# A change to a kernel

A Trainium2 kernel in Tile for eight cores. Each change is traced through the code before it is run; then its result is given, and at the end why.

## The inputs

From the reference program:

~~~python
kernel_name = 'mk_decoder_preln_d1_seqx_r8_529eca'
~~~

The reference program's inputs, by name, type and shape, before any split over the cores:

~~~text
x: bfloat16 [4, 256, 128]
ctx_1024: bfloat16 [4, 1601, 128]
L0_attn_w_attn: bfloat16 [384, 128]
L0_attn_b_attn: bfloat16 [384]
L0_attn_w_proj: bfloat16 [128, 128]
L0_attn_b_proj: bfloat16 [128]
L0_xattn_Wq: bfloat16 [128, 128]
L0_xattn_bq: bfloat16 [128]
L0_xattn_Wk: bfloat16 [128, 128]
L0_xattn_bk: bfloat16 [128]
L0_xattn_Wv: bfloat16 [128, 128]
L0_xattn_bv: bfloat16 [128]
L0_xattn_Wo: bfloat16 [128, 128]
L0_xattn_bo: bfloat16 [128]
L0_ffn_router_w: bfloat16 [128, 8]
L0_ffn_router_b: bfloat16 [8]
L0_ffn_routed_w1: bfloat16 [8, 128, 64]
L0_ffn_routed_w3: bfloat16 [8, 128, 64]
L0_ffn_routed_w2: bfloat16 [8, 64, 128]
L0_ffn_shared_w1: bfloat16 [2, 128, 64]
L0_ffn_shared_w3: bfloat16 [2, 128, 64]
L0_ffn_shared_w2: bfloat16 [2, 64, 128]
~~~

## The kernel

This version passes the check below.

~~~python
import numpy as np
import ml_dtypes
import concourse.bass as bass
from concourse import mybir
BF = mybir.dt.bfloat16
F32 = mybir.dt.float32
ALU = mybir.AluOpType
ACTF = mybir.ActivationFunctionType
AX = mybir.AxisListType
D = 128
H = 16
HD = 8
NCTX = 1601
NKT = 13
EPS = 1e-5
MASKED = -1.0e30
FAR = -3.3e38
TAKEN = -3.0e38
PADV = -2.0e38
KEEP = 50
ISQ = 1.0 / float(np.sqrt(8.0))
N0, N1, N2, NC_ = 24, 40, 64, 104
NROWS = (N0, N1, N2)
def input_shard_spec():
    return {
        "x": (("core_a", "core_b"), None, None),
        "ctx_1024": (("core_a", "core_b"), None, None),
    }
def _const_tables():
    a = np.zeros((8, 128, 256 + 4 * NC_), np.float32)
    b = np.zeros((8, 128, 256 + 128 + 256 + 256), np.float32)
    t = np.arange(128)[:, None]
    j = np.arange(128)[None, :]
    for pid in range(8):
        par = pid % 2
        r = np.arange(64)
        tok = 2 * r + par
        strict = ((j < t) & (j > 0)).astype(np.float32)
        sel = (t == tok[None, :]).astype(np.float32)
        lneg = -(t < tok[None, :]).astype(np.float32)
        z40, z64 = np.zeros((128, 40)), np.zeros((128, 64))
        sel_b = np.concatenate([sel, z40], 1)
        l_b = np.concatenate([lneg, z40], 1)
        l_a = np.concatenate([z64 - 1, lneg[:, 24:]], 1)
        sel_a = np.concatenate([z64, sel[:, 24:]], 1)
        a[pid] = np.concatenate([np.eye(128), strict, sel_b, l_b, l_a, sel_a], 1)
        first = np.ones((128, 128)) * (j > 0)
        smask1 = np.concatenate([first, (j < t).astype(np.float32)], 1)
        cz = (j > tok[:, None])
        eye = (j == tok[:, None])
        def rows(m):
            o = np.zeros((128, m.shape[1]), np.float32)
            o[: m.shape[0]] = m
            return o
        pen0 = rows(cz[:24] * MASKED)
        pen = rows(np.concatenate([
            np.concatenate([np.zeros((64, 128)), cz * FAR], 1),
            np.concatenate([cz[24:] * FAR, np.full((40, 128), FAR)], 1)], 0))
        ney = rows(np.concatenate([
            np.concatenate([np.ones((64, 128)), 1 - eye], 1),
            np.concatenate([1 - eye[24:], np.ones((40, 128))], 1)], 0) * MASKED)
        b[pid] = np.concatenate([smask1, pen0, pen, ney], 1)
    return a.astype(ml_dtypes.bfloat16), b.astype(ml_dtypes.bfloat16)
def kernel(tc, ins, outs):
    nc = tc.nc
    V, S, G, T, SP = nc.vector, nc.scalar, nc.gpsimd, nc.tensor, nc.sync
    out = outs[0]
    ta, tb = _const_tables()
    dca = nc.inline_tensor(ta, name="cst_a")
    dcb = nc.inline_tensor(tb, name="cst_b")
    from contextlib import ExitStack
    es = ExitStack()
    cp = es.enter_context(tc.sbuf_pool(name="cp", bufs=1))
    wk = es.enter_context(tc.sbuf_pool(name="wk", bufs=2))
    pb = es.enter_context(tc.sbuf_pool(name="pb", bufs=4))
    psc = es.enter_context(tc.psum_pool(name="psc", bufs=2))
    pso = es.enter_context(tc.psum_pool(name="pso", bufs=1))
    psx = es.enter_context(tc.psum_pool(name="psx", bufs=1))
    pss = es.enter_context(tc.psum_pool(name="pss", bufs=2))
    pools = {"c": (psc, 2), "o": (pso, 1), "x": (psx, 1), "s": (pss, 1)}
    def bc(ap, shape):
        return ap.to_broadcast(shape)
    def ps(tag, dt=F32):
        pool, banks = pools[tag]
        return pool.tile([128, banks * (512 if dt == F32 else 1024)], dt, name=f"ps_{tag}", tag=f"ps_{tag}")
    hmask = cp.tile([128, H], F32, name="hmask")
    G.memset(hmask[:], ISQ)
    G.affine_select(out=hmask[:], in_=hmask[:], pattern=[[-HD, H]], compare_op=ALU.is_ge, fill=0.0, base=0, channel_multiplier=1)
    G.affine_select(out=hmask[:], in_=hmask[:], pattern=[[HD, H]], compare_op=ALU.is_ge, fill=0.0, base=HD - 1, channel_multiplier=-1)
    hm = {}
    for r in (4, 2):
        t = cp.tile([128, H // r, r], F32, name=f"hmx{r}")
        G.tensor_copy(t[:], hmask[:].rearrange("p (a r) -> p a r", r=r))
        o = cp.tile([128, r], F32, name=f"hm{r}")
        hm[r] = (t, o)
    mhalf = cp.tile([128, 2], F32, name="mhalf")
    G.memset(mhalf[:], -0.5)
    epsc = cp.tile([128, 1], F32, name="epsc")
    V.memset(epsc[:], EPS)
    junk = cp.tile([128, 512], BF, name="junk")
    V.memset(junk[:], 0.0)
    brow = cp.tile([128, 7, D], BF, name="brow")
    V.memset(brow[:], 0.0)
    rrow = cp.tile([128, 8], BF, name="rrow")
    V.memset(rrow[:], 0.0)
    ones = cp.tile([128, 128], BF, name="ones")
    V.memset(ones[:], 1.0)
    S.preload_act_table_set("natural_log_exp_and_others")
    x_sb = cp.tile([128, 2, D], BF, name="x_sb")
    SP.dma_start(out=x_sb[:], in_=ins["x"][0].rearrange("(t p) d -> p t d", p=128))
    wa = cp.tile([128, 3, D], BF, name="wa")
    S.dma_start(out=wa[:], in_=ins["L0_attn_w_attn"].rearrange("(c p) i -> p c i", p=128))
    pid = SP.partition_id()
    ca = cp.tile([128, 256 + 4 * NC_], BF, name="ca")
    SP.dma_start(out=ca[:], in_=dca[bass.ds(pid, 1), :, :].rearrange("o p f -> (o p) f"))
    ident, smask0 = ca[:, 0:128], ca[:, 128:256]
    selb, lb, la, sela = (ca[:, 256 + i * NC_:256 + (i + 1) * NC_] for i in range(4))
    sel = selb[:, 0:64]
    S.dma_start(out=brow[0:1, 0:3, :], in_=ins["L0_attn_b_attn"].rearrange("(o c d) -> o c d", o=1, c=3))
    ctxm = cp.tile([128, 12, D], BF, name="ctxm")
    SP.dma_start(out=ctxm[:], in_=ins["ctx_1024"][0, 0:1536, :].rearrange("(p k) d -> p k d", k=12))
    ctxr = cp.tile([65, D], BF, name="ctxr")
    S.dma_start(out=ctxr[:], in_=ins["ctx_1024"][0, 1536:1601, :])
    wx = cp.tile([128, 5, D], BF, name="wx")
    SP.dma_start(out=wx[:, 0, :], in_=ins["L0_xattn_Wk"][:, :])
    SP.dma_start(out=wx[:, 1, :], in_=ins["L0_xattn_Wv"][:, :])
    cb = cp.tile([128, 896], BF, name="cb")
    SP.dma_start(out=cb[:], in_=dcb[bass.ds(pid, 1), :, :].rearrange("o p f -> (o p) f"))
    smask1, pen0, pen, ney = cb[:, 0:256], cb[:, 256:384], cb[:, 384:640], cb[:, 640:896]
    SP.dma_start(out=wx[:, 2, :], in_=ins["L0_attn_w_proj"][:, :])
    SP.dma_start(out=wx[:, 3, :], in_=ins["L0_xattn_Wq"][:, :])
    SP.dma_start(out=wx[:, 4, :], in_=ins["L0_xattn_Wo"][:, :])
    for k, nm in ((3, "L0_xattn_bq"), (4, "L0_xattn_bk"), (5, "L0_xattn_bv"), (6, "L0_xattn_bo")):
        G.dma_start(out=brow[0:1, k, :], in_=ins[nm].rearrange("(o d) -> o d", o=1))
    prow = cp.tile([128, D], BF, name="prow")
    G.memset(prow[:], 0.0)
    G.dma_start(out=prow[0:1, :], in_=ins["L0_attn_b_proj"].rearrange("(o d) -> o d", o=1))
    G.dma_start(out=rrow[0:1, :], in_=ins["L0_ffn_router_b"].rearrange("(o d) -> o d", o=1))
    va = cp.tile([128, 2, H, 9], BF, name="va")
    G.memset(va[:, :, :, 8:9], 1.0)
    vc = cp.tile([128, NKT, 8, 17], BF, name="vc")
    G.memset(vc[:, :, :, 16:17], 1.0)
    work = cp.tile([128, 264], F32, name="work")
    G.memset(work[:, 256:264], PADV)
    mkc = cp.tile([128, 256], BF, name="mkc")
    G.memset(mkc[:], 0.0)
    rw = cp.tile([128, 8], BF, name="rw")
    G.dma_start(out=rw[:], in_=ins["L0_ffn_router_w"][:, :])
    w1 = cp.tile([128, 10, 64], BF, name="w1")
    w3 = cp.tile([128, 10, 64], BF, name="w3")
    w2 = cp.tile([128, 5, D], BF, name="w2")
    SP.dma_start(out=w1[:, 0:8, :], in_=ins["L0_ffn_routed_w1"].rearrange("e d h -> d e h"))
    SP.dma_start(out=w1[:, 8:10, :], in_=ins["L0_ffn_shared_w1"].rearrange("e d h -> d e h"))
    SP.dma_start(out=w3[:, 0:8, :], in_=ins["L0_ffn_routed_w3"].rearrange("e d h -> d e h"))
    SP.dma_start(out=w3[:, 8:10, :], in_=ins["L0_ffn_shared_w3"].rearrange("e d h -> d e h"))
    SP.dma_start(out=w2[:, 0:4, :], in_=ins["L0_ffn_routed_w2"].rearrange("e h d -> (e h) d").rearrange("(a q) d -> q a d", q=128))
    SP.dma_start(out=w2[:, 4, :], in_=ins["L0_ffn_shared_w2"].rearrange("e h d -> (e h) d"))
    identf = cp.tile([128, 128], F32, name="identf")
    def ln_stats(srcs, n, pool=False):
        k = len(srcs)
        st = wk.tile([128, k, 6], F32, name="ln_st", tag="ln_st")
        mv = wk.tile([128, k, 2], F32, name="ln_mv", tag="ln_mv")
        for t, s in enumerate(srcs):
            V.bn_stats(st[:n, t, :], s)
            V.bn_aggr(mv[:n, t, :], st[:n, t, :])
        rs = wk.tile([128, k], F32, name="ln_rs", tag="ln_rs")
        if pool:
            G.tensor_scalar(rs[:n], mv[:n, :, 1], EPS, None, ALU.add)
            G.tensor_tensor(rs[:n], rs[:n], mhalf[:n, 0:k], ALU.pow)
        else:
            S.activation(rs[:n], mv[:n, :, 1], ACTF.Ln, bias=epsc[:n], scale=1.0)
            S.activation(rs[:n], rs[:n], ACTF.Exp, scale=-0.5)
        return mv, rs
    def layernorm(src, n, name, pool=False):
        mv, rs = ln_stats([src], n, pool)
        xn = wk.tile([128, D], BF, name=name, tag="xn")
        V.tensor_scalar(xn[:n], src, mv[:n, 0, 0:1], rs[:n, 0:1], ALU.subtract, ALU.mult)
        return xn
    def self_pv(po, ptile, n, kt, first, last):
        for h in range(H):
            mm = T.matmul(po[:n, h * 9:(h + 1) * 9], lhsT=ptile[:, h, 0:n], rhs=va[:, kt, h, :],
                          start=(first and h == 0), stop=last, skip_group_check=True)
        return mm
    E = mybir.EngineType
    with tc.manual_schedule(engines={E.PE, E.DVE, E.Activation}):
        pj = ps("c")
        for _ in range(8):
            T.matmul(pj[:, 0:512], lhsT=junk[:, 0:128], rhs=junk[:], start=True, stop=True)
        mv, rs = ln_stats([x_sb[:, 0, :], x_sb[:, 1, :]], 128)
        xn1 = cp.tile([128, 2, D], BF, name="xn1")
        for t in range(2):
            V.tensor_scalar(xn1[:, t, :], x_sb[:, t, :], mv[:, t, 0:1], rs[:, t:t + 1], ALU.subtract, ALU.mult)
        pt = ps("c", BF)
        for c in range(3):
            T.transpose(pt[:, c * 128:(c + 1) * 128], wa[:, c, :], ident)
        waT = cp.tile([128, 3, D], BF, name="waT")
        S.copy(waT[:].rearrange("p a b -> p (a b)"), pt[:, 0:384])
        bcf = cp.tile([128, 6], F32, name="bcf")
        pbc = ps("s")
        for c in range(3):
            T.matmul(pbc[:, c:c + 1], lhsT=brow[:, c, :], rhs=ones[:, 0:1], start=True, stop=True)
        S.copy(bcf[:, 0:3], pbc[:, 0:3])
        pt = ps("x", BF)
        for t in range(2):
            T.transpose(pt[:, t * 128:(t + 1) * 128], xn1[:, t, :], ident)
        xnT = cp.tile([128, 256], BF, name="xnT")
        V.tensor_copy(xnT[:], pt[:, 0:256])
        po = ps("s")
        for t in range(2):
            T.matmul(po[:, t * 64:(t + 1) * 64], lhsT=xn1[:, t, :], rhs=sel, start=True, stop=True)
        xnTo = cp.tile([128, 128], BF, name="xnTo")
        S.copy(xnTo[:], po[:, 0:128])
        pk = ps("o")
        T.matmul(pk[:, 0:256], lhsT=waT[:, 1, :], rhs=xnT[:], start=True, stop=True)
        pq = ps("x")
        T.matmul(pq[0:8, 0:256], lhsT=waT[:, 0, 0:8], rhs=xnT[:], start=True, stop=True)
        pqo = ps("s")
        T.matmul(pqo[:, 0:128], lhsT=waT[:, 0, :], rhs=xnTo[:], start=True, stop=True)
        for _ in range(2):
            T.matmul(pj[:, 0:512], lhsT=junk[:, 0:128], rhs=junk[:], start=True, stop=True)
        kT = cp.tile([128, 256], BF, name="kT")
        S.activation(kT[:], pk[:, 0:256], ACTF.Identity, bias=bcf[:, 1:2], scale=1.0)
        q0T = cp.tile([8, 256], BF, name="q0T")
        V.tensor_scalar(q0T[:], pq[0:8, 0:256], bcf[0:8, 0:1], ISQ, ALU.add, ALU.mult)
        def build_bd(bd, src_ps, bias, n):
            V.scalar_tensor_tensor(
                bd, bc(src_ps.unsqueeze(1), [128, H, n]), bias,
                bc(hmask[:].unsqueeze(2), [128, H, n]), ALU.add, ALU.mult)
        bd0 = cp.tile([128, H, N0], BF, name="bd0")
        build_bd(bd0[:], pqo[:, 0:N0], bcf[:, 0:1], N0)
        psr = ps("s")
        T.matmul(psr[:, 0:128], lhsT=q0T[:, 0:128], rhs=kT[0:8, 0:128], start=True, stop=True)
        psr_last = T.matmul(psr[:, 128:384], lhsT=q0T[:, 128:256], rhs=kT[0:8, :], start=True, stop=True)
        for _ in range(2):
            T.matmul(pj[:, 0:512], lhsT=junk[:, 0:128], rhs=junk[:], start=True, stop=True)
        s0 = cp.tile([128, 128], BF, name="s0")
        V.scalar_tensor_tensor(s0[:], psr[:, 0:128], 0.0, smask0, ALU.max, ALU.mult)
        s1 = cp.tile([128, 256], BF, name="s1")
        V.scalar_tensor_tensor(s1[:], psr[:, 128:384], 0.0, smask1, ALU.max, ALU.mult)
        pf = ps("c")
        T.matmul(pf[:NC_, 0:128], lhsT=la, rhs=s0[:], start=True, stop=False)
        T.matmul(pf[:NC_, 0:128], lhsT=lb, rhs=s1[:, 0:128], start=False, stop=True)
        T.matmul(pf[:NC_, 128:256], lhsT=lb, rhs=s1[:, 128:256], start=True, stop=True)
        V.tensor_tensor(work[:NC_, 0:256], pf[:NC_, 0:256], pen[:NC_, :], ALU.add)
        psf0 = cp.tile([128, H, N0], BF, name="psf0")
        sc0 = ps("s")
        sc0o = sc0[:, 0:H * N0]
        T.matmul(sc0o, lhsT=kT[:, 0:128], rhs=bd0[:], start=True, stop=False)
        T.matmul(sc0o, lhsT=pen0, rhs=bc(ident[:, 0:N0].unsqueeze(1), [128, H, N0]), start=False, stop=False)
        sc0_last = T.matmul(sc0o, lhsT=s0[:], rhs=bc(lb[:, 0:N0].unsqueeze(1), [128, H, N0]), start=False, stop=True)
        S.activation(psf0[:].rearrange("p h i -> p (h i)"), sc0o, ACTF.Exp)
        pv = ps("c")
        for t in range(2):
            T.matmul(pv[:, t * 128:(t + 1) * 128], lhsT=xnT[:, t * 128:(t + 1) * 128], rhs=waT[:, 2, :], start=True, stop=True)
        S.copy(va[:, :, :, 0:8], pv[:, 0:256].rearrange("p (t a b) -> p t a b", t=2, a=H))
        wxT = cp.tile([128, 5, D], BF, name="wxT")
        pt = ps("x", BF)
        for c in range(5):
            T.transpose(pt[:, c * 128:(c + 1) * 128], wx[:, c, :], ident)
        S.copy(wxT[:].rearrange("p a b -> p (a b)"), pt[:, 0:640])
        po_first = ps("o")
        pv0_last = self_pv(po_first, psf0, N0, 0, True, True)
    with tc.issue_after(pv0_last.ins):
        pbc = ps("x")
        for c in range(3):
            T.matmul(pbc[:, c:c + 1], lhsT=brow[:, 3 + c, :], rhs=ones[:, 0:1], start=True, stop=True)
        S.copy(bcf[:, 3:6], pbc[:, 0:3])
    qoT = cp.tile([128, 128], F32, name="qoT")
    V.tensor_scalar(qoT[:], pqo[:, 0:128], bcf[:, 0:1], None, ALU.add)
    bdc = cp.tile([128, H, NC_], BF, name="bdc")
    for a, b, n in ((0, 64, N2), (64, 24, N1)):
        G.tensor_tensor(bdc[:, :, a:a + n], bc(qoT[:, b:b + n].unsqueeze(1), [128, H, n]),
                        bc(hmask[:].unsqueeze(2), [128, H, n]), ALU.mult)
    G.tensor_copy(identf[:], ident)
    for r in (4, 2):
        t, o = hm[r]
        V.tensor_reduce(o[:], t[:].rearrange("p a r -> p r a"), AX.X, ALU.max)
        V.tensor_scalar(o[:], o[:], 0.0, None, ALU.is_gt)
    WkT, WvT, WpT, WqT, WoT = (wxT[:, c, :] for c in range(5))
    def attn_pv(po, ptile, n, vv, first, last, rows=128):
        r = 4 if n <= 32 else 2
        wv = (r // 2) * 17
        for q in range(16 // r):
            m = 128 if q * r * n + 128 <= 16 * n else r * n
            T.matmul(po[:m, q * wv:(q + 1) * wv], lhsT=ptile[:rows, q * r * n:q * r * n + m],
                     rhs=vv[:rows, q * (r // 2):(q + 1) * (r // 2), :].rearrange("p a b -> p (a b)"),
                     start=(first and q == 0), stop=last, skip_group_check=True)
    def attn_out(po, n, bv, wT, row, extras, tag, early=False):
        def residual():
            px = ps("s" if early else tag)
            T.matmul(px[:n, 0:D], lhsT=ones[:, 0:n], rhs=row, start=True, stop=False)
            for l, rh in extras:
                T.matmul(px[:n, 0:D], lhsT=l, rhs=rh, start=False, stop=False)
            return px
        if early:
            px = residual()
        r = 4 if n <= 32 else 2
        rn = r * n
        pr = po[:, 0:136].rearrange("p (a b) -> p a b", b=17)
        rc = wk.tile([128, 8], F32, name="rc", tag="rc" + tag)
        V.reciprocal(rc[:rn], pr[:rn, :, 16])
        y = wk.tile([128, 8, 16], BF, name="y", tag="y" + tag)
        V.tensor_tensor(y[:rn], pr[:rn, :, 0:16], bc(rc[:rn].unsqueeze(2), [rn, 8, 16]), ALU.mult)
        pt = ps(tag, BF)
        T.transpose(pt[:, 0:rn], y[:rn].rearrange("p a b -> p (a b)"), ident[:rn, :rn])
        ym = wk.tile([128, r, n], BF, name="ym", tag="ym" + tag)
        V.scalar_tensor_tensor(ym[:], pt[:, 0:rn].rearrange("p (r n) -> p r n", r=r), bv,
                               bc(hm[r][1][:].unsqueeze(2), [128, r, n]), ALU.add, ALU.mult)
        if not early:
            px = residual()
        for m in range(r):
            T.matmul(px[:n, 0:D], lhsT=ym[:, m, :], rhs=wT, start=False, stop=(m == r - 1))
        return px
    def self_out(po, n, extras, name, ta, tb):
        pr = po[:, 0:144].rearrange("p (a b) -> p a b", b=9)
        rc = wk.tile([128, H], F32, name="rcs", tag="rcs")
        V.reciprocal(rc[:n], pr[:n, :, 8])
        y = wk.tile([128, H, 8], BF, name="ys", tag="ys")
        V.tensor_tensor(y[:n], pr[:n, :, 0:8], bc(rc[:n].unsqueeze(2), [n, H, 8]), ALU.mult)
        pt = ps(ta, BF)
        T.transpose(pt[:, 0:n], y[:n].rearrange("p a b -> p (a b)"), ident[:n, :n])
        yt = wk.tile([128, n], BF, name="yt", tag="yt")
        V.tensor_scalar(yt[:], pt[:, 0:n], bcf[:, 2:3], None, ALU.add)
        px = ps(tb)
        T.matmul(px[:n, 0:D], lhsT=ones[:, 0:n], rhs=prow[:], start=True, stop=False)
        for l, rh in extras:
            T.matmul(px[:n, 0:D], lhsT=l, rhs=rh, start=False, stop=False)
        T.matmul(px[:n, 0:D], lhsT=yt[:], rhs=WpT, start=False, stop=True)
        xn = layernorm(px[:n, 0:D], n, "xn2")
        x1 = cp.tile([128, D], F32, name=name)
        S.copy(x1[:n], px[:n, 0:D])
        pt = ps(ta, BF)
        T.transpose(pt[:, 0:n], xn[:n], ident[:n, :n])
        xt = wk.tile([128, n], BF, name="xt2", tag="xt2")
        V.tensor_copy(xt[:, 0:n], pt[:, 0:n])
        pq = ps(tb)
        T.matmul(pq[:, 0:n], lhsT=WqT, rhs=xt[:, 0:n], start=True, stop=True)
        return x1, pq
    def self_attn_first():
        n = N0
        x1, pq = self_out(po_first, n, [(sel[:, 0:n], x_sb[:, 0, :])], "x1_0", "x", "o")
        bdx = cp.tile([128, H, n], BF, name="bdx0")
        qx0 = cp.tile([128, N0], F32, name="qx0")
        S.activation(qx0[:], pq[:, 0:n], ACTF.Identity, bias=bcf[:, 3:4], scale=1.0)
        G.tensor_tensor(bdx[:], bc(qx0[:].unsqueeze(1), [128, H, n]), bc(hmask[:].unsqueeze(2), [128, H, n]), ALU.mult)
        return x1, bdx
    def prune():
        n = NC_
        for r in range((KEEP + 7) // 8):
            mx = wk.tile([128, 8], F32, name="mx", tag="mx")
            V.max(mx[:n], work[:n])
            left = KEEP - 8 * r
            if left < 8:
                V.memset(mx[:n, left:8], PADV)
            V.match_replace(work[:n], mx[:n], work[:n], TAKEN)
        V.scalar_tensor_tensor(mkc[:n, :], work[:n, 0:256], TAKEN, ney[:n, :], ALU.not_equal, ALU.mult)
    def self_attn_rest():
        p0 = pb.tile([128, H, NC_], BF, name="psc0", tag="psc0", bufs=1)
        p1 = pb.tile([128, H, N2], BF, name="psc1", tag="psc1", bufs=1)
        def b3(ap, hb, n):
            return bc(ap.unsqueeze(1), [128, hb, n])
        for u in range(4):
            sc = ps("s")
            h0 = u * 4
            o = sc[:, 0:4 * NC_]
            T.matmul(o, lhsT=s0[:], rhs=b3(la, 4, NC_), start=True, stop=False)
            T.matmul(o, lhsT=s1[:, 0:128], rhs=b3(lb, 4, NC_), start=False, stop=False)
            T.matmul(o, lhsT=kT[:, 0:128], rhs=bdc[:, h0:h0 + 4, :], start=False, stop=False)
            T.matmul(o, lhsT=mkc[:, 0:128], rhs=b3(ident[:, 0:NC_], 4, NC_), start=False, stop=True)
            S.activation(p0[:, h0:h0 + 4, :].rearrange("p h i -> p (h i)"), o, ACTF.Exp)
        for u in range(2):
            sc = ps("s")
            h0 = u * 8
            o = sc[:, 0:512]
            T.matmul(o, lhsT=s1[:, 128:256], rhs=b3(lb[:, 0:N2], 8, N2), start=True, stop=False)
            T.matmul(o, lhsT=kT[:, 128:256], rhs=bdc[:, h0:h0 + 8, 0:N2], start=False, stop=False)
            T.matmul(o, lhsT=mkc[:, 128:256], rhs=b3(ident[:, 0:N2], 8, N2), start=False, stop=True)
            S.activation(p1[:, h0:h0 + 8, :].rearrange("p h i -> p (h i)"), o, ACTF.Exp)
        po = ps("x")
        self_pv(po, p0, NC_, 0, True, False)
        self_pv(po, p1, N2, 1, False, True)
        x1, pq = self_out(po, NC_, [(selb, x_sb[:, 1, :]), (sela, x_sb[:, 0, :])], "x1_c", "s", "s")
        bdx2 = cp.tile([128, H, N2], BF, name="bdx2")
        bdx1 = cp.tile([128, H, N1], BF, name="bdx1")
        build_bd(bdx2[:], pq[:, 0:N2], bcf[:, 3:4], N2)
        build_bd(bdx1[:], pq[:, N2:NC_], bcf[:, 3:4], N1)
        return x1, bdx2, bdx1
    ctxT = cp.tile([128, NKT * 128], BF, name="ctxT")
    kcT = cp.tile([128, NKT * 128], BF, name="kcT")
    def ctx_prep():
        pt = ps("c", BF)
        for k in range(NKT):
            o = k * 128
            if k < 12:
                T.transpose(pt[:, o:o + 128], ctxm[:, k, :], ident)
            else:
                T.transpose(pt[:, o:o + 65], ctxr[:], ident[0:65, 0:65])
        S.copy(ctxT[:, 0:1024], pt[:, 0:1024])
        S.copy(ctxT[:, 1024:NCTX], pt[:, 1024:NCTX])
        for a, b in ((0, 512), (512, 1024), (1024, NCTX)):
            pk = ps("c")
            for c in range(a, b, 512):
                e = min(c + 512, b)
                T.matmul(pk[:, c - a:e - a], lhsT=WkT, rhs=ctxT[:, c:e], start=True, stop=True)
            S.activation(kcT[:, a:b], pk[:, 0:b - a], ACTF.Identity, bias=bcf[:, 4:5], scale=1.0)
        for tl in (range(0, 4), range(4, 8), range(8, 12), range(12, 13)):
            pv = ps("c")
            m = 128 if tl[0] < 12 else 65
            for i, k in enumerate(tl):
                T.matmul(pv[:m, i * 128:(i + 1) * 128], lhsT=ctxT[:, k * 128:k * 128 + m], rhs=WvT, start=True, stop=True)
            S.copy(vc[:m, tl[0]:tl[-1] + 1, :, 0:16], pv[:m, 0:len(tl) * 128].rearrange("p (t a b) -> p t a b", t=len(tl), a=8))
    def cross_attn(gi, bd):
        n = NROWS[gi]
        hb = 16 if n <= 32 else 8
        nb = 16 // hb
        upt = 2 // nb
        w = hb * n
        po = ps("o")
        pend = []
        def flush(keep):
            while len(pend) > keep:
                kt, p, rows = pend.pop(0)
                attn_pv(po, p, n, vc[:, kt], kt == 0, kt == NKT - 1, rows)
        for k0 in range(0, NKT, upt):
            kk = list(range(k0, min(k0 + upt, NKT)))
            rows = 128 if kk[0] < 12 else 65
            sc = ps("c")
            for i, k in enumerate(kk):
                for b in range(nb):
                    o = (i * nb + b) * 512
                    T.matmul(sc[:rows, o:o + w], lhsT=kcT[:, k * 128:k * 128 + rows],
                             rhs=bd[:, b * hb:(b + 1) * hb, :], start=True, stop=True)
            p = pb.tile([128, upt, 16 * n], BF, name=f"px{gi}", tag=f"px{gi}")
            m = len(kk) * nb
            S.activation(p[:rows, 0:len(kk), :].rearrange("p u (b w) -> p (u b) w", w=w),
                         sc[:rows].rearrange("p (b w) -> p b w", w=512)[:, 0:m, 0:w], ACTF.Exp)
            flush(upt)
            for i, k in enumerate(kk):
                pend.append((k, p[:, i, :], rows))
        flush(0)
        return po
    def cross_out(gi, po, x1, k, k0, tag):
        n = NROWS[gi]
        px = attn_out(po, n, bcf[:, 5:6], WoT, brow[:, 6, :], [(identf[:k, k0:k0 + n], x1[:k])], tag, gi == 1)
        return px
    mine = cp.tile([64, 3, D], BF, name="mine")
    G.memset(mine[:], 0.0)
    def moe(gi, px):
        n = NROWS[gi]
        tail = gi == 1
        tag = "c" if tail else "x"
        xn = layernorm(px[:n, 0:D], n, "xn3", not tail)
        pt = ps(tag, BF)
        T.transpose(pt[:, 0:n], xn[:n], ident[:n, :n])
        xt = wk.tile([128, n], BF, name="xt3", tag="xt3")
        V.tensor_copy(xt[:, 0:n], pt[:, 0:n])
        x2 = cp.tile([128, D], F32, name=f"x2_{gi}")
        V.tensor_copy(x2[:n], px[:n, 0:D])
        pl = ps("o" if tail else "x")
        T.matmul(pl[:n, 0:8], lhsT=ones[:, 0:n], rhs=rrow[:], start=True, stop=False)
        T.matmul(pl[:n, 0:8], lhsT=xt[:, 0:n], rhs=rw[:], start=False, stop=True)
        mx = wk.tile([128, 8], F32, name="rmx", tag="rmx")
        lg = wk.tile([128, 16], F32, name="lg", tag="lg")
        if tail:
            V.max(mx[:n], pl[:n, 0:8])
            V.tensor_scalar(lg[:n, 0:8], pl[:n, 0:8], mx[:n, 0:1], None, ALU.subtract)
            V.memset(mx[:n, 2:8], PADV)
            V.match_replace(lg[:n, 8:16], mx[:n], pl[:n, 0:8], TAKEN)
        else:
            raw = wk.tile([128, 8], F32, name="raw", tag="raw")
            V.tensor_copy(raw[:n], pl[:n, 0:8])
            V.max(mx[:n], raw[:n])
            V.tensor_scalar(lg[:n, 0:8], raw[:n], mx[:n, 0:1], None, ALU.subtract)
            V.memset(mx[:n, 2:8], PADV)
            V.match_replace(lg[:n, 8:16], mx[:n], raw[:n], TAKEN)
        ge = wk.tile([128, 8], F32, name="rge", tag="rge")
        S.activation(ge[:n], lg[:n, 0:8], ACTF.Exp)
        gs = wk.tile([128, 1], F32, name="rgs", tag="rgs")
        V.scalar_tensor_tensor(ge[:n], lg[:n, 8:16], TAKEN, ge[:n], ALU.is_equal, ALU.mult, accum_out=gs[:n])
        V.reciprocal(gs[:n], gs[:n])
        gt = wk.tile([128, 8, 64], BF, name="rgt", tag="rgt")
        if tail:
            S.activation(gt[:n], bc(ge[:n].unsqueeze(2), [n, 8, 64]), ACTF.Copy, scale=gs[:n])
        else:
            G.tensor_scalar(gt[:n], bc(ge[:n].unsqueeze(2), [n, 8, 64]), gs[:n], None, ALU.mult)
        pa, pb_ = ps("s"), ps("s")
        w = 5 * n
        p1, p3 = pa[:, 0:w], pb_[:, 0:w]
        for a in range(5):
            T.matmul(p1[:, a * n:(a + 1) * n], lhsT=w1[:, 2 * a:2 * a + 2, :].rearrange("p a b -> p (a b)"), rhs=xt[:, 0:n], start=True, stop=True)
        for a in range(5):
            T.matmul(p3[:, a * n:(a + 1) * n], lhsT=w3[:, 2 * a:2 * a + 2, :].rearrange("p a b -> p (a b)"), rhs=xt[:, 0:n], start=True, stop=True)
        th = wk.tile([128, w], F32, name="th", tag="th")
        sl = wk.tile([128, w], F32, name="sl", tag="sl")
        hh = wk.tile([128, w], BF, name="hh", tag="hh")
        if tail:
            S.activation(th[:], p1, ACTF.Tanh, scale=0.5)
            V.scalar_tensor_tensor(sl[:], th[:], 1.0, p1, ALU.add, ALU.mult)
            V.scalar_tensor_tensor(hh[:], sl[:], 0.5, p3, ALU.mult, ALU.mult)
        else:
            S.activation(th[:], p1, ACTF.Exp, scale=-1.0)
            V.tensor_scalar(th[:], th[:], 1.0, None, ALU.add)
            V.reciprocal(th[:], th[:])
            V.tensor_tensor(sl[:], th[:], p1, ALU.mult)
            V.tensor_tensor(hh[:], sl[:], p3, ALU.mult)
        pg = ps(tag)
        for a in range(4):
            T.matmul(pg[:, a * n:(a + 1) * n], lhsT=gt[:n, 2 * a:2 * a + 2, :].rearrange("p a b -> p (a b)"), rhs=ident[:n, 0:n], start=True, stop=True)
        V.tensor_tensor(hh[:, 0:4 * n], hh[:, 0:4 * n], pg[:, 0:4 * n], ALU.mult)
        py = ps(tag)
        for i, a in enumerate((4, 0, 1, 2, 3)):
            T.matmul(py[:n, 0:D], lhsT=hh[:, a * n:(a + 1) * n], rhs=w2[:, a, :], start=(i == 0), stop=(i == 4))
        V.tensor_tensor(mine[:n, gi, :], py[:n, 0:D], x2[:n], ALU.add)
    prune()
    x1a, bdx0 = self_attn_first()
    with tc.issue_after(pv0_last.ins):
        ctx_prep()
    with tc.issue_after(pv0_last.ins):
        x1c, bdx2, bdx1 = self_attn_rest()
    po0 = cross_attn(0, bdx0)
    px0 = cross_out(0, po0, x1a, N0, 0, "x")
    moe(0, px0)
    po2 = cross_attn(2, bdx2)
    px2 = cross_out(2, po2, x1c, N2, 0, "x")
    moe(2, px2)
    po1 = cross_attn(1, bdx1)
    px1 = cross_out(1, po1, x1c, NC_, N2, "c")
    moe(1, px1)
    every = cp.tile([64, 3, 8, D], BF, name="every")
    with tc.collective(replica_groups=[list(range(8))], shared_outs=[every[:]], sems=1) as cc:
        (recv,) = cc.sems
        cc.remote_dma_broadcast_einops(every[:], mine[:], remote_sem=recv, repeat="R p g f -> S p g R f")
        cc.wait_inc(recv, 16, acquire=[every[:]])
    ov = out[:, :, :].rearrange("b (r two) d -> r b (two d)", two=2)
    engs = [SP, S, SP]
    for gi, r0 in ((0, 0), (1, 24), (2, 64)):
        n = NROWS[gi]
        engs[gi].dma_start(out=ov[r0:r0 + n], in_=every[:n, gi, :, :].rearrange("p (b two) d -> p b (two d)", two=2))
    es.close()
~~~

## The check

Each version is built for the chip and then run in the instruction-level simulator with its race detector on. The run must end, and the outputs must be finite and agree with the reference within bounds. A version can fail by a data race, a semaphore race, a deadlock, NaN or inf, wrong values, a read of memory that it has not written, or a refusal by the build. The simulator fills memory that was never written with NaN and refuses most reads of bytes that still belong to an earlier tile. Tile gives a tile its slot at its first write; tiles of one tag take their slots in the order in which the code first writes them, while other ready work may be reordered; a deadlock over slots is found when the kernel is built. The race detector takes semaphore waits and drains, with what follows from them, as order. Queue order serves between TensorE's matmuls and transposes, except in the row-tile case below; on another engine it does not order a compute instruction's write after an earlier compute instruction's read, whatever the distance. It also counts as data races, when nothing orders them, two engines on one PSUM bank and 32-partition quadrant, reads included; two matmuls from different row tiles of one tiling mode into one bank and quadrant; and two Pool instructions in which different Q7 cores both read or both write the same 16 partitions, the cores being counted from each operand's start partition. A wait on an engine's compute instruction covers its earlier compute instructions. Most reads of SBUF or PSUM bytes last written under another tensor's name are refused, padding included.

## Change 1, to the kernel above

~~~diff
--- before.py
+++ after.py
@@ -285,32 +285,6 @@
             T.matmul(po[:m, q * wv:(q + 1) * wv], lhsT=ptile[:rows, q * r * n:q * r * n + m],
                      rhs=vv[:rows, q * (r // 2):(q + 1) * (r // 2), :].rearrange("p a b -> p (a b)"),
                      start=(first and q == 0), stop=last, skip_group_check=True)
-    def attn_out(po, n, bv, wT, row, extras, tag, early=False):
-        def residual():
-            px = ps("s" if early else tag)
-            T.matmul(px[:n, 0:D], lhsT=ones[:, 0:n], rhs=row, start=True, stop=False)
-            for l, rh in extras:
-                T.matmul(px[:n, 0:D], lhsT=l, rhs=rh, start=False, stop=False)
-            return px
-        if early:
-            px = residual()
-        r = 4 if n <= 32 else 2
-        rn = r * n
-        pr = po[:, 0:136].rearrange("p (a b) -> p a b", b=17)
-        rc = wk.tile([128, 8], F32, name="rc", tag="rc" + tag)
-        V.reciprocal(rc[:rn], pr[:rn, :, 16])
-        y = wk.tile([128, 8, 16], BF, name="y", tag="y" + tag)
-        V.tensor_tensor(y[:rn], pr[:rn, :, 0:16], bc(rc[:rn].unsqueeze(2), [rn, 8, 16]), ALU.mult)
-        pt = ps(tag, BF)
-        T.transpose(pt[:, 0:rn], y[:rn].rearrange("p a b -> p (a b)"), ident[:rn, :rn])
-        ym = wk.tile([128, r, n], BF, name="ym", tag="ym" + tag)
-        V.scalar_tensor_tensor(ym[:], pt[:, 0:rn].rearrange("p (r n) -> p r n", r=r), bv,
-                               bc(hm[r][1][:].unsqueeze(2), [128, r, n]), ALU.add, ALU.mult)
-        if not early:
-            px = residual()
-        for m in range(r):
-            T.matmul(px[:n, 0:D], lhsT=ym[:, m, :], rhs=wT, start=False, stop=(m == r - 1))
-        return px
     def self_out(po, n, extras, name, ta, tb):
         pr = po[:, 0:144].rearrange("p (a b) -> p a b", b=9)
         rc = wk.tile([128, H], F32, name="rcs", tag="rcs")
@@ -439,75 +413,89 @@
                 pend.append((k, p[:, i, :], rows))
         flush(0)
         return po
-    def cross_out(gi, po, x1, k, k0, tag):
-        n = NROWS[gi]
-        px = attn_out(po, n, bcf[:, 5:6], WoT, brow[:, 6, :], [(identf[:k, k0:k0 + n], x1[:k])], tag, gi == 1)
-        return px
     mine = cp.tile([64, 3, D], BF, name="mine")
     G.memset(mine[:], 0.0)
-    def moe(gi, px):
+    def finish(gi, po, x1, k, k0, tags):
+        tp, tx, tl, t1, t3, tg, ty = tags
         n = NROWS[gi]
         tail = gi == 1
-        tag = "c" if tail else "x"
-        xn = layernorm(px[:n, 0:D], n, "xn3", not tail)
-        pt = ps(tag, BF)
+        r = 4 if n <= 32 else 2
+        rn = r * n
+        px = ps(tx)
+        T.matmul(px[:n, 0:D], lhsT=ones[:, 0:n], rhs=brow[:, 6, :], start=True, stop=False)
+        T.matmul(px[:n, 0:D], lhsT=identf[:k, k0:k0 + n], rhs=x1[:k], start=False, stop=False)
+        pr = po[:, 0:136].rearrange("p (a b) -> p a b", b=17)
+        rc = wk.tile([128, 8], F32, name="rc", tag="rc")
+        V.reciprocal(rc[:rn], pr[:rn, :, 16])
+        y = wk.tile([128, 8, 16], BF, name="y", tag="y")
+        V.tensor_tensor(y[:rn], pr[:rn, :, 0:16], bc(rc[:rn].unsqueeze(2), [rn, 8, 16]), ALU.mult)
+        yield
+        pt = ps(tp, BF)
+        T.transpose(pt[:, 0:rn], y[:rn].rearrange("p a b -> p (a b)"), ident[:rn, :rn])
+        ym = wk.tile([128, r, n], BF, name="ym", tag="ym")
+        V.scalar_tensor_tensor(ym[:], pt[:, 0:rn].rearrange("p (r n) -> p r n", r=r), bcf[:, 5:6],
+                               bc(hm[r][1][:].unsqueeze(2), [128, r, n]), ALU.add, ALU.mult)
+        yield
+        for m in range(r):
+            T.matmul(px[:n, 0:D], lhsT=ym[:, m, :], rhs=WoT, start=False, stop=(m == r - 1))
+        mv, rs = ln_stats([px[:n, 0:D]], n, not tail)
+        yield
+        if not tail:
+            yield
+        xn = wk.tile([128, D], BF, name="xn3", tag="xn")
+        V.tensor_scalar(xn[:n], px[:n, 0:D], mv[:n, 0, 0:1], rs[:n, 0:1], ALU.subtract, ALU.mult)
+        x2 = cp.tile([128, D], F32, name=f"x2_{gi}")
+        V.tensor_copy(x2[:n], px[:n, 0:D])
+        if not tail:
+            yield
+        pt = ps(tp, BF)
         T.transpose(pt[:, 0:n], xn[:n], ident[:n, :n])
         xt = wk.tile([128, n], BF, name="xt3", tag="xt3")
         V.tensor_copy(xt[:, 0:n], pt[:, 0:n])
-        x2 = cp.tile([128, D], F32, name=f"x2_{gi}")
-        V.tensor_copy(x2[:n], px[:n, 0:D])
-        pl = ps("o" if tail else "x")
+        yield
+        pl = ps(tl)
         T.matmul(pl[:n, 0:8], lhsT=ones[:, 0:n], rhs=rrow[:], start=True, stop=False)
         T.matmul(pl[:n, 0:8], lhsT=xt[:, 0:n], rhs=rw[:], start=False, stop=True)
-        mx = wk.tile([128, 8], F32, name="rmx", tag="rmx")
-        lg = wk.tile([128, 16], F32, name="lg", tag="lg")
-        if tail:
-            V.max(mx[:n], pl[:n, 0:8])
-            V.tensor_scalar(lg[:n, 0:8], pl[:n, 0:8], mx[:n, 0:1], None, ALU.subtract)
-            V.memset(mx[:n, 2:8], PADV)
-            V.match_replace(lg[:n, 8:16], mx[:n], pl[:n, 0:8], TAKEN)
-        else:
-            raw = wk.tile([128, 8], F32, name="raw", tag="raw")
-            V.tensor_copy(raw[:n], pl[:n, 0:8])
-            V.max(mx[:n], raw[:n])
-            V.tensor_scalar(lg[:n, 0:8], raw[:n], mx[:n, 0:1], None, ALU.subtract)
-            V.memset(mx[:n, 2:8], PADV)
-            V.match_replace(lg[:n, 8:16], mx[:n], raw[:n], TAKEN)
-        ge = wk.tile([128, 8], F32, name="rge", tag="rge")
-        S.activation(ge[:n], lg[:n, 0:8], ACTF.Exp)
-        gs = wk.tile([128, 1], F32, name="rgs", tag="rgs")
-        V.scalar_tensor_tensor(ge[:n], lg[:n, 8:16], TAKEN, ge[:n], ALU.is_equal, ALU.mult, accum_out=gs[:n])
-        V.reciprocal(gs[:n], gs[:n])
-        gt = wk.tile([128, 8, 64], BF, name="rgt", tag="rgt")
-        if tail:
-            S.activation(gt[:n], bc(ge[:n].unsqueeze(2), [n, 8, 64]), ACTF.Copy, scale=gs[:n])
-        else:
-            G.tensor_scalar(gt[:n], bc(ge[:n].unsqueeze(2), [n, 8, 64]), gs[:n], None, ALU.mult)
-        pa, pb_ = ps("s"), ps("s")
         w = 5 * n
-        p1, p3 = pa[:, 0:w], pb_[:, 0:w]
+        p1 = ps(t1)
+        p3 = ps(t3)
         for a in range(5):
             T.matmul(p1[:, a * n:(a + 1) * n], lhsT=w1[:, 2 * a:2 * a + 2, :].rearrange("p a b -> p (a b)"), rhs=xt[:, 0:n], start=True, stop=True)
         for a in range(5):
             T.matmul(p3[:, a * n:(a + 1) * n], lhsT=w3[:, 2 * a:2 * a + 2, :].rearrange("p a b -> p (a b)"), rhs=xt[:, 0:n], start=True, stop=True)
+        mx = wk.tile([128, 8], F32, name="rmx", tag="rmx")
+        lg = wk.tile([128, 16], F32, name="lg", tag="lg")
+        V.max(mx[:n], pl[:n, 0:8])
+        V.tensor_scalar(lg[:n, 0:8], pl[:n, 0:8], mx[:n, 0:1], None, ALU.subtract)
+        V.memset(mx[:n, 2:8], PADV)
+        V.match_replace(lg[:n, 8:16], mx[:n], pl[:n, 0:8], TAKEN)
+        ge = wk.tile([128, 8], F32, name="rge", tag="rge")
+        gs = wk.tile([128, 1], F32, name="rgs", tag="rgs")
+        gt = wk.tile([128, 8, 64], BF, name="rgt", tag="rgt")
         th = wk.tile([128, w], F32, name="th", tag="th")
         sl = wk.tile([128, w], F32, name="sl", tag="sl")
         hh = wk.tile([128, w], BF, name="hh", tag="hh")
+        S.activation(ge[:n], lg[:n, 0:8], ACTF.Exp)
+        V.scalar_tensor_tensor(ge[:n], lg[:n, 8:16], TAKEN, ge[:n], ALU.is_equal, ALU.mult, accum_out=gs[:n])
+        V.reciprocal(gs[:n], gs[:n])
+        S.activation(th[:], p1[:, 0:w], ACTF.Tanh, scale=0.5)
+        geb = bc(ge[:n].unsqueeze(2), [n, 8, 64])
         if tail:
-            S.activation(th[:], p1, ACTF.Tanh, scale=0.5)
-            V.scalar_tensor_tensor(sl[:], th[:], 1.0, p1, ALU.add, ALU.mult)
-            V.scalar_tensor_tensor(hh[:], sl[:], 0.5, p3, ALU.mult, ALU.mult)
+            S.activation(gt[:n], geb, ACTF.Copy, scale=gs[:n])
         else:
-            S.activation(th[:], p1, ACTF.Exp, scale=-1.0)
-            V.tensor_scalar(th[:], th[:], 1.0, None, ALU.add)
-            V.reciprocal(th[:], th[:])
-            V.tensor_tensor(sl[:], th[:], p1, ALU.mult)
-            V.tensor_tensor(hh[:], sl[:], p3, ALU.mult)
-        pg = ps(tag)
+            G.tensor_scalar(gt[:n], geb, gs[:n], None, ALU.mult)
+        V.scalar_tensor_tensor(sl[:], th[:], 1.0, p1[:, 0:w], ALU.add, ALU.mult)
+        V.scalar_tensor_tensor(hh[:], sl[:], 0.5, p3[:, 0:w], ALU.mult, ALU.mult)
+        yield
+        if not tail:
+            yield
+            yield
+        pg = ps(tg)
         for a in range(4):
             T.matmul(pg[:, a * n:(a + 1) * n], lhsT=gt[:n, 2 * a:2 * a + 2, :].rearrange("p a b -> p (a b)"), rhs=ident[:n, 0:n], start=True, stop=True)
         V.tensor_tensor(hh[:, 0:4 * n], hh[:, 0:4 * n], pg[:, 0:4 * n], ALU.mult)
-        py = ps(tag)
+        yield
+        py = ps(ty)
         for i, a in enumerate((4, 0, 1, 2, 3)):
             T.matmul(py[:n, 0:D], lhsT=hh[:, a * n:(a + 1) * n], rhs=w2[:, a, :], start=(i == 0), stop=(i == 4))
         V.tensor_tensor(mine[:n, gi, :], py[:n, 0:D], x2[:n], ALU.add)
@@ -518,14 +506,44 @@
     with tc.issue_after(pv0_last.ins):
         x1c, bdx2, bdx1 = self_attn_rest()
     po0 = cross_attn(0, bdx0)
-    px0 = cross_out(0, po0, x1a, N0, 0, "x")
-    moe(0, px0)
-    po2 = cross_attn(2, bdx2)
-    px2 = cross_out(2, po2, x1c, N2, 0, "x")
-    moe(2, px2)
-    po1 = cross_attn(1, bdx1)
-    px1 = cross_out(1, po1, x1c, NC_, N2, "c")
-    moe(1, px1)
+    with tc.manual_schedule(engines={E.PE, E.DVE, E.Activation}):
+        S.preload_act_table_set("exp_and_others")
+        side = [finish(0, po0, x1a, N0, 0, ("s", "x", "x", "s", "s", "x", "x"))]
+        next(side[0])
+        pend = []
+        po = {2: ps("o")}
+        def flush():
+            gi, kt, p, rows = pend.pop(0)
+            attn_pv(po[gi], p, NROWS[gi], vc[:, kt], kt == 0, kt == NKT - 1, rows)
+            if gi == 2 and kt == NKT - 1:
+                side.append(finish(2, po[2], x1c, N2, 0, ("s", "x", "x", "s", "o", "x", "x")))
+                next(side[-1])
+        for gi, bd in ((2, bdx2), (1, bdx1)):
+            n = NROWS[gi]
+            w = 8 * n
+            for kt in range(NKT):
+                rows = 128 if kt < 12 else 65
+                sc = ps("c")
+                for b in range(2):
+                    T.matmul(sc[:rows, b * 512:b * 512 + w], lhsT=kcT[:, kt * 128:kt * 128 + rows],
+                             rhs=bd[:, b * 8:(b + 1) * 8, :], start=True, stop=True)
+                p = pb.tile([128, H * n], BF, name=f"px{gi}", tag=f"px{gi}")
+                S.activation(p[:rows].rearrange("p (b w) -> p b w", w=w),
+                             sc[:rows].rearrange("p (b w) -> p b w", w=512)[:, :, 0:w], ACTF.Exp)
+                for g in list(side):
+                    if next(g, "end") == "end":
+                        side.remove(g)
+                if pend:
+                    if gi == 1 and kt == 1:
+                        po[1] = ps("s")
+                    flush()
+                pend.append((gi, kt, p, rows))
+        flush()
+        side.append(finish(1, po[1], x1c, NC_, N2, ("c", "o", "s", "c", "c", "x", "x")))
+        while side:
+            for g in list(side):
+                if next(g, "end") == "end":
+                    side.remove(g)
     every = cp.tile([64, 3, 8, D], BF, name="every")
     with tc.collective(replica_groups=[list(range(8))], shared_outs=[every[:]], sems=1) as cc:
         (recv,) = cc.sems
~~~

### Trace

1. The diff, hunk by hunk.
 - `attn_out` is removed. It took tags `rcx`/`rcc`, `yx`/`yc` and `ymx`/`ymc`.
 - `cross_out` and `moe` are replaced by a generator `finish`, with PSUM tags given as `(tp, tx, tl, t1, t3, tg, ty)`. `rc`, `y` and `ym` become single tags. `raw` disappears, and SiLU uses Tanh for every group.
 - The eight calls after `po0` become a second `tc.manual_schedule` on PE, DVE and Activation. It has a table preload, inline score loops for groups 2 and 1, `po[2]` in `o`, `po[1]` in `s`, and interleaved generators.

2. Removed names. `cross_out`, `moe` and `attn_out` have no remaining caller. `cross_attn` stays for group 0, with its own local `pend` and `flush`. The outer `flush` reads `pend`, `po` and `side` from `kernel`, all bound before its first call. `po` becomes a dict only after `po0` is returned, and the helpers that take `po` have it as parameter or local. The pool name `pb` is not rebound: the old `pb_` is gone. Nothing dangles.

3. Yield count of a non-tail `finish`. The yields come after `y` (1), `ym` (2), the statistics (3), extra (4), after `x2` (5), after `xt` (6), after `hh` (7), two extra (8, 9), and after the `pg` multiply (10). Then `py` and the end.
 - Group 0: `next(side[0])` takes yield 1. Loop trips kt=0..8 of gi=2 take yields 2 to 10, and kt=9 ends and removes it.
 - Group 2: its last product is flushed at gi=1, kt=0, after the side loop. There the generator is appended and takes yield 1. Trips kt=1..9 take 2 to 10, and kt=10 ends it.
 - Group 1: it is appended after the final `flush()`, and the `while side` loop drains it.
 No two generators are alive at once. The iteration is over `list(side)`, so the removal is safe.

4. `pend` by hand. At gi=2, kt=0 it is empty, so there is no flush; (2,0) is appended. At kt=1 (2,0) is flushed. At gi=1, kt=0 (2,12) is flushed. At kt=1 `po[1] = ps("s")` is made just before (1,0) is flushed. At kt=12 (1,11) is flushed, and the final call takes (1,12). Each group gets 13 products: the first with `kt == 0`, the last with `kt == NKT - 1`.

5. Does tag `o` (one slot) lock? `po0` is last read by the `y` multiply in the first `next`, emitted before `po[2]`'s first write at kt=1. `po[2]` is last read by group 2's `y` at gi=1, kt=0. Group 2's `p3` takes `o` at kt=6 and is read by `hh` in that same step. The tail's `px` takes `o` after the loop. Each predecessor's last reader is emitted before the next write, so in-order queues can proceed.

6. Does tag `x` (one slot) lock? Group 0: `px` is last read by `V.tensor_copy(x2[:n], px[:n, 0:D])` at yield 5; `pl` starts after yield 6. `pl` is last read by `match_replace`, `pg` by the `hh` multiply, and `py` by the write of `mine` at kt=9. Group 2 takes `px` at gi=1, kt=0, after that. Its `py` ends at kt=10, before the tail's `pg`. The chain is linear.

7. Tag `s` has two slots, and `po[1]` holds one from gi=1, kt=1 to the tail's `y`. Group 2's first `pt` is written at kt=1 before `po[1]` and released by `ym` in that step. Its second `pt` comes at kt=5 and `p1` at kt=6. If slots strictly rotated, the sequence pt A, po[1] B, pt A, p1 B would make `p1` wait for `po[1]`, whose later products sit behind it in PE order: a deadlock. Tile however allocates from a pool of free slots, so `p1` takes the one `pt` left.
 The tail's `pl` in `s` likewise has the other slot, and by then `po[1]` has been read. Group 0 needs two for `p1` and `p3`; its second `pt` was read by `xt` a step before.

8. Tag `c` has two slots of two banks. Each `sc` is read by one Exp in its own trip. The tail uses `pt`, `pt`, `p1`, `p3`: each `pt` is read by `ym` or `xt` before the next pair, so `p1` and `p3` fit.

9. Sizes and views. `p` is `[128, 16n]`; `p[:rows]` splits as 2 × 8n, matching `sc` split 2 × 512 and cut to 8n (512 for n=64, 320 for n=40). For n=40, q=6 reads 480..608 and q=7 reads 560..640, within 640. The largest `p1` is 5·64=320 columns, one bank. `rn` is 96, 128, 80.

10. Accumulation. `px` is opened with `start=True` early and finished after other matmuls have run. Could another `first_mm` clear its bits? The Trainium skill says the clear covers the whole 2 KiB bank on the written quadrants, so only a sharer of the bank matters. `px` owns its one-bank tile until `x2`. `po[1]` and `po[2]` each own a bank too, and their q=0 product covers all 128 partitions, clearing the bits for q=1 to 7. The sums stay right.

11. Operand legality. Group 0 and 2 now run `V.max`, a subtract and `match_replace` straight from `pl`; each has one PSUM tensor input, as Vector allows. `sl` reads `th` in SBUF and `p1` in PSUM, `hh` reads `sl` and `p3`. The Pool `tensor_scalar` reads `ge` and `gs`, both SBUF. No Pool operand is in PSUM.

12. Bank sharing between engines. `p1` is read by the ScalarE Tanh and then by Vector's `sl`, which needs `th`, so the two are ordered. `px` is read by Vector alone. `sc` is written by PE and read by ScalarE through Tile's dependencies. No pair is left unordered.

13. Values. `(tanh(x/2)+1)·x·0.5·p3` equals SiLU times `p3`, the former tail formula. Expert order 4,0,1,2,3 and `hh[:, 0:4 * n]` are unchanged. `identf[:k, k0:k0 + n]` gets k=24, 64, 104 and k0=0, 0, 64, as before.

14. Activation tables. `exp_and_others` holds exp and tanh, but the tail's `ln_stats` uses Ln. The Trainium skill states that the back end places a load before every activation that needs another set. The cost is time. The old code already mixed Tanh with a different preload.

15. In-order cycles. Pool is outside the manual list, so `rs` and `gt` are free there, and they need only Vector or ScalarE results emitted earlier. Every wait of PE, DVE or Activation points to an earlier emission. SBUF tags `rc`, `y`, `ym`, `xn`, `lg` with two slots serve one generator at a time. Space shrinks through the merged tags.

16. Weighing. No certain fault was met. The riskiest new access is `po[1] = ps("s")` held across group 2's `pt` and `p1`; it closes on free-pool allocation, with `ym` and `xt` releasing the other slot. What remains is slot behaviour in a second manual block, a deadlock if anything. The forecast is a pass.

Verdict before the run: it passes the check (chance of passing: 80 in 100).

### Result

The version passed the check.

## Why change 1 passed

A near version deadlocked:

~~~text
concourse.bass_interp.DeadlockException: Deadlock detected!
Tile ps_x_624 (needed by I-625, InstMatmult from kernel.py::434) is waiting for a slot of tag 'ps_x' (without tag= or offset=, a tile's tag is its name) of pool 'psx' (bufs=1); all of that tag's slots are held by ps_x_611.
If the tiles on a line above must be live at the same time, raise bufs= for their tag or give some of them another tag.
Core 0, ins I-627, InstTensorScalarPtr from kernel.py::436 deadlocked waiting for instruction I-625, InstMatmult from kernel.py::434 to complete in instruction I-627
[cut]
~~~

From that version to this one:

~~~diff
--- before.py
+++ after.py
@@ -509,5 +509,5 @@
     with tc.manual_schedule(engines={E.PE, E.DVE, E.Activation}):
         S.preload_act_table_set("exp_and_others")
-        side = [finish(0, po0, x1a, N0, 0, ("x", "x", "x", "s", "s", "x", "x"))]
+        side = [finish(0, po0, x1a, N0, 0, ("s", "x", "x", "s", "s", "x", "x"))]
         next(side[0])
         pend = []
@@ -517,5 +517,5 @@
             attn_pv(po[gi], p, NROWS[gi], vc[:, kt], kt == 0, kt == NKT - 1, rows)
             if gi == 2 and kt == NKT - 1:
-                side.append(finish(2, po[2], x1c, N2, 0, ("x", "x", "x", "s", "o", "x", "x")))
+                side.append(finish(2, po[2], x1c, N2, 0, ("s", "x", "x", "s", "o", "x", "x")))
                 next(side[-1])
         for gi, bd in ((2, bdx2), (1, bdx1)):
@@ -540,5 +540,5 @@
                 pend.append((gi, kt, p, rows))
         flush()
-        side.append(finish(1, po[1], x1c, NC_, N2, ("c", "s", "o", "c", "c", "x", "x")))
+        side.append(finish(1, po[1], x1c, NC_, N2, ("c", "o", "s", "c", "c", "x", "x")))
         while side:
             for g in list(side):
~~~

The place most easily broken is tag `x`, which has one slot (`psx`, bufs=1). In `finish`, `px = ps(tx)` is written first, with `tx` = "x" for groups 0 and 2. It stays live through the closing `WoT` matmuls, `ln_stats` and `V.tensor_copy(x2[:n], px[:n, 0:D])`. Between its opening and those reads comes `pt = ps(tp, BF)` with its transpose. In the near version `tp` was also "x" for groups 0 and 2. The transpose then waits for `px`'s slot, while `px` cannot be released until its `WoT` matmuls, which need `ym`, which reads `pt`.

The message shows this: `ps_x_624` waits for the only slot, held by `ps_x_611`, and an `InstTensorScalarPtr` (likely the `ym` instruction) waits for matmul I-625 (likely the transpose).

The passing version sends both `pt` tiles to "s", which has two slots. Group 0 has both; group 2's first `pt` is read by `ym` before `po[1]` is written, and its second is read by `xt` before `p1 = ps(t1)`. After `px`'s last read, `pl`, `pg` and `py` pass through `x` one after another. The deciding rule, that a tile needs a free slot of its tag, comes from the message.

On a chip. No chip run of this version is shown, and a pass in the simulator leaves that open.

The trace in hindsight. The forecast was right. Steps 6 and 7 decided it: `px`, `pl`, `pg`, `py` follow one another in `x`, and `pt` in `s` always finds a slot. Step 16 ranks `po[1]` as the riskiest access; the near version broke instead on `px` across `pt`, a span step 6 passes over without naming it. Step 12's "`px` is read by Vector alone" holds for the tail too: `px` is read only by `V.bn_stats`, `xn` and `x2`, all on Vector. Step 7 rested on free-pool allocation, which the pass agrees with; step 14 leaned on automatic table loads. The result settles the doubt about slots in the second manual block.

To carry over. When an accumulator is opened earlier, list every tile of its tag first written before the accumulator's last read, and check that the tag has a free slot for each when it is first written, above all for a tile the accumulation itself depends on.
